# Splitting each trip's running bucket counts in the edge sort into two half-trips with separate carries, on the tensor and scalar engines

A Trainium2 kernel in raw Bass, reviewed for correctness before it was run.

## The reference

~~~python
import numpy as np
import jax
import jax.numpy as jnp
def _softmax(x, axis=-1):
    return jax.nn.softmax(x, axis=axis)
def _gelu(x):
    return jax.nn.gelu(x, approximate=True)
def _silu(x):
    return jax.nn.silu(x)
def _sigmoid(x):
    return jax.nn.sigmoid(x)
def _layernorm(x, axis=-1, eps=1e-05):
    m = jnp.mean(x, axis=axis, keepdims=True)
    v = jnp.var(x, axis=axis, keepdims=True)
    return (x - m) / jnp.sqrt(v + eps)
def _scatter_add(tgt, idx, src, axis=0):
    return tgt.at[idx].add(src)
def _segment_sum(src, seg, n):
    return jax.ops.segment_sum(src, seg, n)
kernel_name = 'mk_gnn_resnorm_d1_gnn_r64_0eac73'
def setup_inputs(seed: int=0):
    np.random.seed(seed)
    _w = jnp.asarray
    def _rec_inputs():
        import jax
        import jax.numpy as jnp
        _gk = jax.random.key(seed)
        x = -0.000202 + 1 * jax.random.normal(jax.random.fold_in(_gk, 1), (100000, 128), jnp.float32)
        src = jax.random.randint(jax.random.fold_in(_gk, 2), (50000,), 0, 100000, jnp.int32)
        dst = jnp.minimum((100000 * jax.random.uniform(jax.random.fold_in(_gk, 3), (50000,)) ** 2.0).astype(jnp.int32), 99999)
        _o = jnp.argsort(dst, stable=True)
        src = src[_o]
        dst = dst[_o]
        return (x, src, dst)
    x, src, dst = _rec_inputs()
    def _L0_gnn_setup():
        import jax, jax.numpy as jnp
        import numpy as np
        N_NODES = 50000
        N_EDGES = 12500
        IN_CH = 128
        OUT_CH = 128
        key = jax.random.key(seed)
        k1, k2, k3, k4 = jax.random.split(key, 4)
        x = jax.random.normal(k1, (N_NODES, IN_CH), dtype=jnp.float32)
        edge_index = jax.random.randint(k2, (2, N_EDGES), 0, N_NODES, dtype=jnp.int64)
        W = jax.random.normal(k3, (OUT_CH, IN_CH), dtype=jnp.float32) / np.sqrt(IN_CH)
        b = jax.random.normal(k4, (OUT_CH,), dtype=jnp.float32) * 0.01
        agg_weight = jnp.ones((1,), dtype=jnp.float32)
        return {'x': x, 'edge_index': edge_index, 'W': W, 'b': b, 'agg_weight': agg_weight}
    _L0_gnn_all = _L0_gnn_setup()
    _L0_gnn_in = {k: v for k, v in _L0_gnn_all.items() if k in ('W', 'b', 'agg_weight')}
    del _L0_gnn_all
    return {'x': x, 'src': src, 'dst': dst, 'L0_gnn_W': _L0_gnn_in['W'], 'L0_gnn_b': _L0_gnn_in['b'], 'L0_gnn_agg_weight': _L0_gnn_in['agg_weight']}
def reference(x, src, dst, L0_gnn_W, L0_gnn_b, L0_gnn_agg_weight):
    import jax
    import jax.numpy as jnp
    def _L0_gnn_ref(x, edge_index, W, b, agg_weight):
        import jax, jax.numpy as jnp
        import numpy as np
        N_NODES = 50000
        N_EDGES = 12500
        IN_CH = 128
        OUT_CH = 128
        row, col = (edge_index[0], edge_index[1])
        messages = jnp.einsum('ei,oi->eo', x[col], W) + b
        out = jax.ops.segment_sum(messages * agg_weight, row, num_segments=x.shape[0])
        return out
    edge_index = jnp.stack([src, dst])
    x = _layernorm(x + _L0_gnn_ref(x, edge_index, L0_gnn_W, L0_gnn_b, L0_gnn_agg_weight), axis=-1)
    return x
_drawn_inputs = setup_inputs
def setup_inputs(seed=0):
    import zlib
    import numpy as np
    out = dict(_drawn_inputs(seed))
    spreads = {}
    factors = {'L0_gnn_b': 8.0}
    for name, (base, spread) in spreads.items():
        noise = np.random.default_rng([zlib.crc32(name.encode()), seed]).standard_normal(out[name].shape)
        drawn = base * np.exp(spread * noise) if base else spread * noise
        out[name] = jnp.asarray(drawn.astype(out[name].dtype))
    for name, factor in factors.items():
        out[name] = (out[name] * factor).astype(out[name].dtype)
    return out
~~~

## The kernel before

This version passed the check below.

Parts that the change does not touch are left out, as marked.

~~~python
import concourse.bass as bass
from concourse import mybir
from contextlib import ExitStack
def gnn_resnorm_kernel(nc, x, src, dst, W, b, agg_weight, hi_scratch, place_scratch, out, most=128):
    f32, i32 = mybir.dt.float32, mybir.dt.int32
    bf16, f16 = mybir.dt.bfloat16, mybir.dt.float16
    ALU, ACT, AX = mybir.AluOpType, mybir.ActivationFunctionType, mybir.AxisListType.X
    P = 128
    N, D = x.shape
    E = src.shape[0]
    GN = 4 * P
    G = N // GN
    PL = (N - G * GN) // 4
    GA = G + 1
    SPAN_G, LISTS = 4, 9
    SPAN_N = SPAN_G * GN
    SPAN_BITS = 11
    PERIODS = GA // SPAN_G
    NB = LISTS * PERIODS
    TAIL = 80
    FIRST = [-(-SPAN_N * k // LISTS) for k in range(LISTS + 1)]
    WIN = [(FIRST[k] - TAIL) % GN for k in range(LISTS)]
    WIDTH = [FIRST[k + 1] - FIRST[k] + TAIL for k in range(LISTS)]
    SW = max(WIDTH) + max(WIDTH) % 2
    TAIL_FROM = SPAN_N - LISTS * TAIL
    CLASS = [[k for k in range(LISTS) if max(FIRST[k] - TAIL, 0) // GN == u] for u in range(SPAN_G)]
    PARTS = []
    for u in range(SPAN_G):
        PARTS.append([])
        for k in range(LISTS + 1):
            start = FIRST[k] - TAIL
            lo, hi = max(start, u * GN), min(start + WIDTH[k % LISTS], (u + 1) * GN)
            if lo < hi:
                PARTS[u % SPAN_G].append((k, lo - start, hi - start, lo - u * GN))
    LO = 16
    LO_BITS = 4
    HI = 56
    NS = HI * LO // 2
    C = -(-E // P)
    BC = 16
    B = -(-C // BC)
    CA = B * BC
    KB = 4
    BY_PE = [10] * (B - 2) + [13, C - (B - 1) * BC]
    SCATTERS = C - sum(BY_PE)
    PAD = 1 << 17
    FULL = 1 << 30
    RING = 8
    R = 8
    RO = 4
    RX = 4
    EPS = 1e-5
    assert NS > NB and GA % SPAN_G == 0 and 1 << SPAN_BITS == SPAN_N and 1 << LO_BITS == LO and CA <= KB * P and GN == 512 and NB <= 512 and N <= 1 << 17
    ctx = ExitStack()
    with ctx:
        def sb(name, shape, dt=f32):
            return ctx.enter_context(nc.sbuf_tensor(name, shape, dt))
        def sem(name):
            return ctx.enter_context(nc.semaphore(name))
        def at_least(eng, s, count):
            if not isinstance(count, int) or count > 0:
                eng.wait_ge(s, count)
        ones = sb("ones", [P, P])
        ident = sb("ident", [P, P])
        earlier = sb("earlier", [P, P])
        later = sb("later", [P, P])
        ident_bf = sb("ident_bf", [P, P], bf16)
        not_earlier = sb("not_earlier", [P, 4, P], bf16)
        iota_nb = sb("iota_nb", [P, NB], f16)
        iota_win = sb("iota_win", [P, 2 * GN])
        iota_hi = sb("iota_hi", [P, HI, 2], bf16)
        part = sb("part", [P, 1])
        ones_deg = sb("ones_deg", [P, 2, P], bf16)
# ... lines 74 to 86 left out
        e2 = sb("e2", [P, KB, P], i32)
        pos = sb("pos", [P, KB, P], i32)
        chunk = sb("chunk", [P, KB, P], i32)
        bucket = sb("bucket", [P, KB, P], i32)
        word1 = sb("word1", [P, KB, P], i32)
        word2 = sb("word2", [P, KB, P], i32)
        hi_rows = sb("hi_rows", [P, KB, P], bf16)
        turn = sb("turn", [P, 5, KB, P])
        t_col = sb("t_col", [P, KB * P])
        hi_col = sb("hi_col", [P, KB * P], bf16)
        lo_col = sb("lo_col", [P, KB * P], bf16)
        word_col = sb("word_col", [P, KB * P, 2])
        w1_col, w2_col = word_col[:, :, 0], word_col[:, :, 1]
        ratio_col = sb("ratio_col", [P, KB * P])
        src_col = sb("src_col", [P, KB * P])
        dst_col = sb("dst_col", [P, KB * P])
        src_idx = sb("src_idx", [P, KB * P], i32)
        dst_idx = sb("dst_idx", [P, KB * P], i32)
        counts = sb("counts", [HI, LO])
        guard = sb("guard", [HI, LO])
        excess = sb("excess", [HI, LO // 2])
        excess_row = sb("excess_row", [1, NS])
        spill_row = sb("spill_row", [1, NS + 1])
        zero_row = sb("zero_row", [1, NS])
        spilled = sb("spilled", [HI, LO // 2])
        head_end = sb("head_end", [HI, LO // 2])
        origin = sb("origin", [P, LO], bf16)
        most_hi = sb("most_hi", [HI, 1])
        most_all = sb("most_all", [P, 1])
        over = sb("over", [P, 1], i32)
        before_now = sb("before_now", [P, 2, (BC + 1) * LO], bf16)
        own = sb("own", [P, BC, LO], bf16)
        place_at = sb("place_at", [P, BC])
        beyond = sb("beyond", [P, BC])
        slot = sb("slot", [P, 2, BC])
        t_now = sb("t_now", [P, 2, BC])
        place_row = sb("place_row", [P, B, BC], i32)
        linear = sb("linear", [P, BC])
        keep = sb("keep", [P, 1])
        dump = sb("dump", [P, B, BC])
        most_wide = sb("most_wide", [HI, P])
        scattered = sb("scattered", [P, NB, 2])
        turned = turn[:].rearrange("p a k r -> p (a k r)")
        tab1, tab2 = turned[:, 0:NB], turned[:, NB:2 * NB]
        emp, low4 = (turned[:, i * NB:(i + 1) * NB].bitcast(i32) for i in (2, 3))
        tabi = sb("tabi", [P, NB], i32)
        tabq = sb("tabq", [P, NB], i32)
        table = sb("table", [P, NB, 2], i32)
        now = sb("now", [P, RX, LISTS, 2], i32)
        xg = sb("xg", [P, RX, LISTS, D])
        with ExitStack() as sorting:
            def sort_sb(name, shape, dt):
                return sorting.enter_context(nc.sbuf_tensor(name, shape, dt))
            oh_lo = sort_sb("oh_lo", [P, B, BC // 2, LO, 2], bf16)
            oh_hi = sort_sb("oh_hi", [P, B, BC // 2, HI, 2], bf16)
            hi_row = sort_sb("hi_row", [P, 2, BC * P], bf16)
            oh_hiT = sort_sb("oh_hiT", [P, 2, BC * P], bf16)
            same_hi = sort_sb("same_hi", [P, 2, 4, P], bf16)
            oh_t = sort_sb("oh_t", [P, RING, NB], bf16)
            oh_s1 = sort_sb("oh_s1", [P, RING, P], bf16)
            oh_s2 = sort_sb("oh_s2", [P, RING, P], bf16)
# ... lines 148 to 174 left out
        bank = [ctx.enter_context(nc.psum_tensor(f"bank{i}", [P, 512], f32)) for i in range(8)]
        TABLES = bank[0:2]
        PREFIX = bank[2:4]
        SORT = bank[4:6]
        SAME = bank[6:8]
        AGG, OUT, DEG = bank[0:2], bank[2:4] + bank[6:8], bank[4:6]
# ... lines 181 to 208 left out
        s_hiT = sem("s_hiT")
        s_prefix = sem("s_prefix")
        s_bnow = sem("s_bnow")
        s_same = sem("s_same")
        s_samec = sem("s_samec")
        s_q = sem("s_q")
        s_own = sem("s_own")
        s_place_at = sem("s_place_at")
# ... lines 217 to 271 left out
        def part_of(k, quarter):
# ... lines 273 to 275 left out
            return cuts[quarter], cuts[quarter + 1]
        def hi_of(k, i):
            return oh_hi[:, k, i // 2, :, i % 2]
        def lo_of(k, i):
            return oh_lo[:, k, i // 2, :, i % 2]
        def before_tile(k, i):
# ... lines 282 to 291 left out
        def _(sp):
# ... lines 293 to 303 left out
            sp.dma_start(w_sb[:], W).then_inc(s_w, 16)
            sp.dma_start(b_bc[:], b.rearrange("(o d) -> o d", o=1).broadcast_to([P, D])).then_inc(s_w, 16)
            sp.dma_start(aw[:], agg_weight.rearrange("(o d) -> o d", o=1).broadcast_to([P, 1])).then_inc(s_w, 16)
            sp.wait_ge(s_rows, 1)
            sp.dma_start(hi_scratch.rearrange("(k r p) -> r k p", r=P, p=P), hi_rows[:]).then_inc(s_scratch, 16)
            sp.wait_ge(s_scratch, 16)
            def load_rows(k):
                at_least(sp, s_hiT, k - 1)
                sp.dma_start(hi_row[:, k % 2], hi_scratch[k * (BC * P):(k + 1) * (BC * P)].rearrange(
                    "(o n) -> o n", o=1).broadcast_to([P, BC * P])).then_inc(s_hrow[k % 2], 16)
            load_rows(0)
            load_rows(1)
# ... lines 316 to 318 left out
            sp.wait_ge(s_excess, 1)
            sp.dma_start(excess_row[:].rearrange("o (h c) -> o h c", h=HI), excess[:]).then_inc(s_excess_row, 16)
            sp.wait_ge(s_spill, 2)
            sp.dma_start(spilled[:], spill_row[:, 0:NS].rearrange("o (h c) -> o h c", h=HI)).then_inc(s_spilled, 16)
            for k in range(2, B):
                load_rows(k)
# ... lines 325 to 342 left out
            with sp.Else():
                sp.wait_ge(s_place, C - SCATTERS)
                def load(g, u, n, period, m, mn):
                    at_least(sp, s_h, g - R + 1)
                    if g == G:
                        sp.dma_start(xt[0:PL, u], x[G * GN:N, :].rearrange("(p j) d -> p j d", j=4)).then_inc(s_x[u], 16)
# ... lines 349 to 362 left out
        def _(pool):
# ... lines 364 to 366 left out
            nc.gpsimd.memset(scattered[:], 0.0).then_inc(s_blank, 1)
            nc.gpsimd.iota(iota_hi[:], [[1, HI], [0, 2]], base=0, channel_multiplier=0,
                           allow_small_or_imprecise_dtypes=True).then_inc(s_const, 1)
            nc.gpsimd.iota(part[:], [[0, 1]], base=0, channel_multiplier=1,
                           allow_small_or_imprecise_dtypes=True).then_inc(s_const, 1)
            pool.wait_ge(s_made, 1)
            nc.gpsimd.affine_select(out=ident[:], in_=ones[:], compare_op=ALU.is_equal, fill=0.0, base=0,
# ... lines 374 to 378 left out
            nc.gpsimd.iota(iota_nb[:], [[1, NB]], base=0, channel_multiplier=0,
                           allow_small_or_imprecise_dtypes=True).then_inc(s_const, 1)
            nc.gpsimd.iota(iota_win[:].rearrange("p (a n) -> p a n", a=2), [[0, 2], [1, GN]], base=0, channel_multiplier=0,
                           allow_small_or_imprecise_dtypes=True).then_inc(s_const, 1)
            nc.gpsimd.memset(eps[:], EPS).then_inc(s_const, 1)
            nc.gpsimd.memset(guard[:], float(P)).then_inc(s_made, 1)
            pool.wait_ge(s_made, 2)
            nc.gpsimd.affine_select(out=guard[:], in_=guard[:], compare_op=ALU.is_equal, fill=0.0, base=-2 * NB,
                                    pattern=[[1, LO]], channel_multiplier=LO).then_inc(s_const, 1)
            nc.gpsimd.iota(dump[:].rearrange("p k c -> p (k c)"), [[P, CA]], base=P * NB, channel_multiplier=1,
                           allow_small_or_imprecise_dtypes=True).then_inc(s_const, 1)
            nc.gpsimd.memset(ones_deg[:], 0.0).then_inc(s_zeroed, 1)
            pool.wait_ge(s_zeroed, 1)
# ... lines 392 to 394 left out
            nc.gpsimd.memset(origin[:], 0.0).then_inc(s_const, 1)
            nc.gpsimd.memset(before_now[:], 0.0).then_inc(s_const, 1)
            pool.wait_ge(s_const, 15)
            pool.wait_ge(s_cvt, 6)
# ... lines 399 to 402 left out
            for k in range(B - 1):
                pool.wait_ge(s_row, k + 1)
                pool.nop(nofuse=True)
                for i in range(BY_PE[k], BC):
                    nc.gpsimd.indirect_dma_start(
# ... lines 408 to 412 left out
            with pool.If(flag):
# ... lines 414 to 418 left out
                with pool.Fori(0, C) as c:
                    pool.wait_ge(z_now, 2 * c + 2)
                    pool.nop(nofuse=True)
                    nc.gpsimd.indirect_dma_start(
                        out=xg1[:], out_offset=None, in_=x, in_offset=bass.IndirectOffsetOnAxis(ap=now_dst[:], axis=0),
                        bounds_check=last_node, oob_is_err=False).then_inc(z_xg, 16)
                    nc.gpsimd.indirect_dma_start(
                        out=hg[:], out_offset=None, in_=out, in_offset=bass.IndirectOffsetOnAxis(ap=now_src[:], axis=0),
                        bounds_check=last_node, oob_is_err=False).then_inc(z_hg, 16)
                    pool.wait_ge(z_hnew, c + 1)
                    pool.nop(nofuse=True)
                    nc.gpsimd.indirect_dma_start(
                        out=out, out_offset=bass.IndirectOffsetOnAxis(ap=widx[:], axis=0), in_=msg[:], in_offset=None,
                        bounds_check=last_node, oob_is_err=False).then_inc(z_scat, 16)
                    pool.wait_ge(z_scat, c * 16 + 16)
                    pool.nop(nofuse=True)
            with pool.Else():
                pool.wait_ge(s_clean, 1)
                def gather(g, u, n, period, m, mn):
                    if u % SPAN_G == 0:
                        pool.wait_ge(s_idx, period + 1)
                        pool.nop(nofuse=True)
                    for k in CLASS[u % SPAN_G]:
                        nc.gpsimd.indirect_dma_start(
# ... lines 443 to 445 left out
                rounds([(gather, 0)])
        @block.tensor
        def _(pe):
            pe.wait_ge(s_const, 4)
            pe.wait_ge(s_w, 48)
            nc.tensor.transpose(bank[7][:, 0:P], w_sb[:], ident[:]).then_inc(s_cols, 1)
            def turn_rows(to, rows):
                for k in range(KB):
                    last = nc.tensor.transpose(to[:, k * P:(k + 1) * P], rows[:, k, :], ident[:])
                last.then_inc(s_cols, 1)
            pe.wait_ge(s_rows, 3)
            turn_rows(bank[1], turn[:, 1])
            turn_rows(bank[2], turn[:, 2])
            for k in range(B):
                pe.wait_ge(s_ohk, k + 1)
                for i in range(BC):
                    last = nc.tensor.matmul(SORT[0][0:HI, 0:LO], hi_of(k, i), lo_of(k, i),
                                            start=(k == 0 and i == 0), stop=(k == B - 1 and i == BC - 1),
                                            skip_group_check=True)
            last.then_inc(s_hist, 1)
            pe.wait_ge(s_rows, 7)
            turn_rows(bank[0], turn[:, 0])
            turn_rows(bank[3], word1[:].bitcast(f32))
            turn_rows(bank[2], word2[:].bitcast(f32))
            turn_rows(bank[6], turn[:, 3])
            turn_rows(bank[1], turn[:, 4])
            pe.wait_ge(s_zero, 1)
            pe.wait_ge(s_cvt, 6)
            def count(k, q, place_some):
                hot = lambda i: oh_hiT[:, q, i * P:(i + 1) * P]
                def prefix():
                    at_least(pe, s_bnow, k - 1)
                    for i in range(BC):
                        left = BC - i
                        nc.tensor.matmul(PREFIX[q][0:HI, (i + 1) * LO:(BC + 1) * LO].rearrange("h (c l) -> h c l", l=LO),
                                         hi_of(k, i), lo_of(k, i).unsqueeze(1).broadcast_to([P, left, LO]),
                                         start=(i == 0), stop=False, skip_group_check=True)
                    if k:
                        pe.wait_ge(s_bnow, k)
                        carried = before_now[:, 1 - q, BC * LO:(BC + 1) * LO]
                    else:
                        pe.wait_ge(s_origin, 2)
                        carried = origin[:]
                    nc.tensor.matmul(PREFIX[q][0:HI, 0:(BC + 1) * LO].rearrange("h (c l) -> h c l", l=LO),
                                     ident_bf[:, 0:HI], carried.unsqueeze(1).broadcast_to([P, BC + 1, LO]),
                                     start=False, stop=True, skip_group_check=True).then_inc(s_prefix, 1)
                def same(c):
                    at_least(pe, s_samec, k * 4 + (c - 1))
                    nc.tensor.matmul(SAME[c % 2][:], ident_bf[:], not_earlier[:].rearrange("p c e -> p (c e)"),
                                     start=True, stop=False, skip_group_check=True)
                    for j in range(4):
                        last = nc.tensor.matmul(SAME[c % 2][:, j * P:(j + 1) * P], hot(4 * c + j), hot(4 * c + j),
                                                start=False, stop=True, skip_group_check=True)
                    last.then_inc(s_same, 1)
                def add(c):
                    pe.wait_ge(s_samec, k * 4 + (c + 1))
                    for j in range(4):
                        i = 4 * c + j
                        ranks = SORT[q][:, i * LO:(i + 1) * LO]
                        nc.tensor.matmul(ranks, hot(i), before_now[:, q, i * LO:(i + 1) * LO], start=True, stop=False,
                                         skip_group_check=True)
                        last = nc.tensor.matmul(ranks, same_hi[:, c % 2, j], lo_of(k, i), start=False, stop=True,
                                                skip_group_check=True)
                    return last
                if k:
                    prefix()
                pe.wait_ge(s_hiT, k + 1)
                same(0)
                same(1)
                if k == 0:
                    prefix()
                    pe.wait_ge(s_mx, 1)
                    nc.tensor.matmul(SORT[1][:, 0:HI], most_wide[:], ident[0:HI, 0:HI], start=True, stop=True).then_inc(s_mxT, 1)
                place_some(*part_of(k, 0))
                pe.wait_ge(s_bnow, k + 1)
                at_least(pe, s_own, k - 1)
                if k == 1:
                    pe.wait_ge(s_over, 1)
                add(0)
                same(2)
                add(1)
                same(3)
                place_some(*part_of(k, 1))
                add(2)
                add(3).then_inc(s_q, 1)
                place_some(*part_of(k, 2))
            def place(k, q, lo, hi):
                for i in range(lo, hi):
                    no = before_tile(k, i)
                    pe.wait_ge(s_oh, 2 * no + 2)
                    pe.wait_ge(s_oh2, no + 1)
                    for w, hot in ((0, oh_s1[:, no % RING]), (1, oh_s2[:, no % RING])):
                        last = nc.tensor.matmul(TABLES[w][:, 0:NB], hot, oh_t[:, no % RING], start=(no == 0),
                                                stop=False, skip_group_check=True)
                    last.then_inc(s_place, 1)
            lagging(count, place)
            pe.wait_ge(s_over, 1)
            flag = pe.value_load(over[0:1, 0:1], min_val=0, max_val=1)
            with pe.If(flag):
                pe.wait_ge(s_dec1, 1)
                pe.wait_ge(s_dec2, 1)
                with pe.Fori(0, C) as c:
                    pe.wait_ge(z_xg, 16 * c + 16)
                    nc.tensor.transpose(pT, xg1[:], ident[:]).then_inc(z_pT, 1)
                    pe.wait_ge(z_xgT, 2 * c + 2)
                    nc.tensor.matmul(pR, ones[:], diag[:], start=True, stop=True)
                    nc.tensor.matmul(pM, xgT[:], wT[:], start=True, stop=True).then_inc(z_msg_ps, 1)
                    pe.wait_ge(z_msg, c + 1)
                    pe.wait_ge(z_eq, c + 1)
                    nc.tensor.matmul(pC, eq[:], msg[:], start=True, stop=True).then_inc(z_comb, 1)
            with pe.Else():
                pe.wait_ge(s_dec1, 1)
                pe.wait_ge(s_dec2, 1)
                def aggregate(g, u, n, period, m, mn):
# ... lines 560 to 570 left out
                    else:
                        m1 = (m + 1) % RX
                        pe.wait_ge(s_first[m1], 16 * mn + (32 if m1 == 0 else 16))
                        pe.wait_ge(s_sel, LISTS * period + LISTS + 1)
                    sums, counts_of = AGG[q], DEG[g // 2 % 2]
                    lists = [((m + k // LISTS) % RX, (m + k // LISTS) % 2, k % LISTS, slice(lo, hi), slice(at, at + hi - lo))
                             for k, lo, hi, at in parts]
                    at_least(pe, s_aggc, g - 1)
                    for i, (ring, half, k, cols, nodes) in enumerate(lists):
                        last = nc.tensor.matmul(sums[:, nodes], xg[:, ring, k], sel[:, half, k, cols],
                                                start=(i == 0), stop=(i == len(lists) - 1), skip_group_check=True)
                    last.then_inc(s_sum, 1)
                    if q == 0:
                        at_least(pe, s_degc, g // 2 - 1)
                    for i, (ring, half, k, cols, nodes) in enumerate(lists):
                        last = nc.tensor.matmul(counts_of[:, nodes], ones_deg[:, q], selh[:, half, k, cols],
                                                start=(q == 0 and i == 0), stop=(q == 1 and i == len(lists) - 1),
                                                skip_group_check=True)
                    last.then_inc(s_agg, 1)
                def project(g, u, n, period, m, mn):
                    pe.wait_ge(s_aggc, g + 1)
                    pe.wait_ge(s_degc, g // 2 + 1)
                    at_least(pe, s_h, g - 3)
                    q = u % 2
                    nodes = [slice(j * P, (j + 1) * P) for j in range(4)]
                    for j in range(4):
                        nc.tensor.matmul(OUT[u % RO][:, nodes[j]], aggT[:, u % RO, nodes[j]], wT[:], start=(j == 0), stop=False,
                                         skip_group_check=True)
                    for j in range(4):
                        last = nc.tensor.matmul(OUT[u % RO][:, nodes[j]], deg[:, g // 2 % 2, nodes[j]], b3[:, q], start=False, stop=True,
                                                skip_group_check=True)
                    last.then_inc(s_out, 1)
                rounds([(aggregate, 0), (project, 2)])
        @block.vector
        def _(dve):
# ... lines 606 to 610 left out
            V = nc.vector
            LSR, LSL, AND, OR, XOR = (ALU.logical_shift_right, ALU.logical_shift_left, ALU.bitwise_and,
# ... lines 613 to 626 left out
            V.tensor_scalar(e0[:], bucket[:], LO_BITS, None, LSR)
            after(V.tensor_scalar(e1[:], bucket[:], LO - 1, None, AND))
            V.tensor_copy(hi_rows[:], e0[:]).then_inc(s_rows, 1)
            V.tensor_copy(turn[:, 1], e0[:]).then_inc(s_rows, 1)
# ... lines 631 to 637 left out
            for k in range(B):
                cols = slice(k * BC, (k + 1) * BC)
                pairs = lambda column, width: column[:, cols].rearrange("p (c two) -> p c two", two=2).unsqueeze(2).broadcast_to(
                    [P, BC // 2, width, 2])
                digits = lambda width: iota_hi[:, 0:width].unsqueeze(1).broadcast_to([P, BC // 2, width, 2])
                V.tensor_tensor(oh_lo[:, k], pairs(lo_col, LO), digits(LO), ALU.is_equal)
                V.tensor_tensor(oh_hi[:, k], pairs(hi_col, HI), digits(HI), ALU.is_equal).then_inc(s_ohk, 1)
            dve.wait_ge(s_dst, 48)
            V.tensor_scalar(e2[:], dst_rows[:], 4, 16, LSR, LSL)
# ... lines 647 to 652 left out
            V.tensor_copy(turn[:, 4], dst_rows[:]).then_inc(s_rows, 1)
            V.tensor_copy(ident_bf[:], ident[:])
            V.tensor_scalar(not_earlier[:], later[:].unsqueeze(1).broadcast_to([P, 4, P]), -1.0, None, ALU.add
                            ).then_inc(s_zero, 1)
            V.memset(spill_row[:, 0:1], 0.0).then_inc(s_spill, 1)
# ... lines 658 to 662 left out
            dve.wait_ge(s_hist, 1)
            after(V.tensor_tensor(counts[:], SORT[0][0:HI, 0:LO], guard[:], ALU.add))
            heads, tails = (counts[:].rearrange("h (c two) -> h c two", two=2)[:, :, i] for i in range(2))
            V.scalar_tensor_tensor(excess[:], heads, -float(P), tails, ALU.add, ALU.add).then_inc(s_excess, 1)
# ... lines 667 to 688 left out
            after(V.tensor_reduce(most_hi[:], head_end[:], AX, ALU.max))
            V.tensor_scalar(most_wide[:], ones[0:HI], most_hi[:], None, ALU.mult).then_inc(s_mx, 1)
            def rank(k, q, hots_some):
                if k > 1:
                    dve.wait_ge(s_hrow[q], 16 * (k // 2) + 16)
                    dve.wait_ge(s_q, k - 1)
                    V.tensor_scalar(oh_hiT[:, q], hi_row[:, q], part[:], None, ALU.is_equal).then_inc(s_hiT, 1)
                if k == 0:
# ... lines 697 to 703 left out
                if k == 1:
                    after(V.reciprocal(ratio_col[:, early:], w1_col[:, early:]))
                    V.tensor_tensor(ratio_col[:, early:], w2_col[:, early:], ratio_col[:, early:], ALU.mult
                                    ).then_inc(s_ratio, 1)
                dve.wait_ge(s_q, k + 1)
                V.tensor_tensor(own[:].rearrange("p (c two) l -> p c two l", two=2),
                                SORT[q][:, 0:BC * LO].rearrange("p (c two l) -> p c two l", two=2, l=LO),
# ... lines 711 to 726 left out
            def spread(k, q, lo, hi):
                dve.wait_ge(s_slot, 2 * k + 2)
                for i in range(lo, hi):
                    no = before_tile(k, i)
                    at_least(dve, s_place, no - RING + 1)
                    V.tensor_scalar(oh_s1[:, no % RING], iota_nb[:, 0:P], slot[:, q, i:i + 1],
                                    w1_col[:, k * BC + i:k * BC + i + 1], ALU.is_equal, ALU.mult).then_inc(s_oh, 1)
# ... lines 734 to 758 left out
            with dve.If(flag):
# ... lines 760 to 783 left out
                def layernorm(p, g):
# ... lines 785 to 789 left out
                    dve.wait_ge(z_var, 5 * g + 2)
                    V.tensor_tensor(hh, hh, st[0:p, 1, :].unsqueeze(2).broadcast_to([p, 4, D]), ALU.subtract
                                    ).then_inc(z_var, 1)
                    dve.wait_ge(z_var, 5 * g + 3)
# ... lines 794 to 800 left out
                    dve.wait_ge(z_std, 2 * g + 2)
                    V.tensor_tensor(hh, hh, st[0:p, 2, :].unsqueeze(2).broadcast_to([p, 4, D]), ALU.mult
                                    ).then_inc(z_norm, 1)
                with dve.Fori(0, G) as g:
                    layernorm(P, g)
                layernorm(PL, G)
            with dve.Else():
# ... lines 808 to 811 left out
                def fetch(g, u, n, period, m, mn):
                    if u % SPAN_G == 0 and not (g < RX * SPAN_G):
                        at_least(dve, s_agg, g - (RX - 1) * SPAN_G)
                        V.tensor_copy(now[:, m].rearrange("p k w -> p (k w)"),
                                      table[:, bass.ds(period * LISTS, LISTS)].rearrange("p k w -> p (k w)")
                                      ).then_inc(s_idx, 1)
                def select(g, u, n, period, m, mn):
                    dve.wait_ge(s_idx, period + 1)
                    at_least(dve, s_agg, g - (SPAN_G + 2))
                    for k in CLASS[u % SPAN_G]:
                        V.tensor_scalar(sel[:, m % 2, k, 0:WIDTH[k]], iota_win[:, WIN[k]:WIN[k] + WIDTH[k]],
                                        now[:, m, k, 1:2], None, ALU.is_equal).then_inc(s_sel, 1)
                def add_x(g, u, n, period, m, mn):
                    dve.wait_ge(s_out, g + 1)
                    dve.wait_ge(s_x[u], 16 * n + 16)
                    at_least(dve, s_y, 4 * g - 4 * R + 4)
                    V.scalar_tensor_tensor(h[:, u].rearrange("p j d -> p (j d)"), OUT[u % RO][:], aw[:],
                                           xt[:, u].rearrange("p j d -> p (j d)"), ALU.mult, ALU.add).then_inc(s_h, 1)
                def moments(g, u, n, period, m, mn):
                    dve.wait_ge(s_h, g + 1)
                    for j in range(4):
                        V.bn_stats(stats[:, u, j], h[:, u, j]).then_inc(s_stats, 1)
                def combine(g, u, n, period, m, mn):
                    dve.wait_ge(s_stats, 4 * g + 4)
                    dve.nop(nofuse=True)
                    for j in range(4):
                        V.bn_aggr(mv[:, u, j], stats[:, u, j]).then_inc(s_mv, 1)
                def invert(g, u, n, period, m, mn):
                    dve.wait_ge(s_std, g + 1)
                    V.reciprocal(rstd[:, u], std[:, u]).then_inc(s_rstd, 1)
                def recentre(g, u, n, period, m, mn):
                    dve.wait_ge(s_rstd, 2 * g + 1)
                    V.scalar_tensor_tensor(shift[:, u], mv[:, u, :, 0], -1.0, rstd[:, u], ALU.mult, ALU.mult
                                           ).then_inc(s_rstd, 1)
                rounds([(fetch, 0), (add_x, 13), (select, 7), (moments, 13), (invert, 14), (combine, 13),
                             (recentre, 14)])
        @block.scalar
        def _(act):
            act.wait_ge(s_cols, 1)
            nc.scalar.copy(wT[:], bank[7][:, 0:P]).then_inc(s_cvt, 1)
            for turned_back, (column, turned) in enumerate(((t_col[:], bank[0]), (w1_col, bank[3]), (w2_col, bank[2]),
                                                            (src_col[:], bank[6]), (dst_col[:], bank[1]))):
                act.wait_ge(s_cols, 4 + turned_back)
                nc.scalar.copy(column, turned[:]).then_inc(s_cvt, 1)
            def clip(k, q, scale_some):
                act.wait_ge(s_prefix, k + 1)
                at_least(act, s_q, k - 1)
                nc.scalar.copy(before_now[0:HI, q], PREFIX[q][0:HI, 0:(BC + 1) * LO]).then_inc(s_bnow, 1)
                def same(c):
                    act.wait_ge(s_same, k * 4 + (c + 1))
                    nc.scalar.activation(same_hi[:, c % 2].rearrange("p j e -> p (j e)"), SAME[c % 2][:], ACT.Relu
                                         ).then_inc(s_samec, 1)
                scale_some(*part_of(k, 0))
                same(0)
                same(1)
                scale_some(*part_of(k, 1))
                same(2)
                same(3)
                scale_some(*part_of(k, 2))
            def second_word(k, q, lo, hi):
                act.wait_ge(s_ratio, 1 if k < 4 else 2)
                for i in range(lo, hi):
                    no = before_tile(k, i)
                    act.wait_ge(s_oh, 2 * no + 1)
                    at_least(act, s_place, no - RING + 1)
                    nc.scalar.activation(oh_s2[:, no % RING], oh_s1[:, no % RING], ACT.Copy, scale=ratio_col[:, k * BC + i:k * BC + i + 1]
                                         ).then_inc(s_oh2, 1)
            lagging(clip, second_word)
            act.wait_ge(s_place, C - SCATTERS)
            nc.scalar.copy(tab2, TABLES[1][:, 0:NB]).then_inc(s_dec2, 1)
            act.wait_ge(s_over, 1)
            flag = act.value_load(over[0:1, 0:1], min_val=0, max_val=1)
            with act.If(flag):
                def root(p, g):
                    act.wait_ge(z_var, 5 * g + 5)
                    nc.scalar.activation(st[0:p, 3, :], st[0:p, 0, :], ACT.Sqrt).then_inc(z_std, 1)
                with act.Fori(0, G) as g:
                    root(P, g)
                root(PL, G)
            with act.Else():
                def keep_sums(g, u, n, period, m, mn):
                    act.wait_ge(s_sum, g + 1)
                    at_least(act, s_out, g - 3)
                    nc.scalar.copy(aggT[:, u % RO], AGG[u % 2][:]).then_inc(s_aggc, 1)
                    if u % 2:
                        act.wait_ge(s_agg, g + 1)
                        nc.scalar.copy(deg[:, g // 2 % 2], DEG[g // 2 % 2][:]).then_inc(s_degc, 1)
                def spread_of(g, u, n, period, m, mn):
                    act.wait_ge(s_mv, 4 * g + 4)
                    nc.scalar.activation(std[:, u], mv[:, u, :, 1], ACT.Sqrt, bias=eps[:]).then_inc(s_std, 1)
                def normalise(g, u, n, period, m, mn):
                    act.wait_ge(s_rstd, 2 * g + 2)
                    at_least(act, s_st[u], 16 * n)
                    for j in range(4):
                        nc.scalar.activation(y[:, u, j], h[:, u, j], ACT.Identity, bias=shift[:, u, j:j + 1],
                                             scale=rstd[:, u, j:j + 1]).then_inc(s_y, 1)
                rounds([(keep_sums, 0), (spread_of, 3), (normalise, 4)])
_INS = ['x', 'src', 'dst', 'L0_gnn_W', 'L0_gnn_b', 'L0_gnn_agg_weight']
def kernel(**inputs):
# ... lines 911 to 913 left out
    from concourse.bass_utils import run_bass_kernel_spmd as _run
    nc = _bacc.Bacc("TRN2", target_bir_lowering=False, num_devices=1)
    arrays, args = {}, []
    for name in _INS:
        a = _np.ascontiguousarray(inputs[name])
        arrays[f"in_{name}"] = a
        args.append(nc.dram_tensor(f"in_{name}", a.shape, _mybir.dt.from_np(a.dtype), kind="ExternalInput").ap())
    slots = 4 * 128 * 128
    args.append(nc.dram_tensor("hi_scratch", (slots,), _mybir.dt.bfloat16, kind="Internal").ap())
    args.append(nc.dram_tensor("place_scratch", (128 * (441 + 400), 2), _mybir.dt.float32, kind="Internal").ap())
    args.append(nc.dram_tensor("out_0", inputs['x'].shape, _mybir.dt.float32, kind="ExternalOutput").ap())
# ... lines 925 to 928 left out
~~~

## The change

The running count per bucket, built in PSUM for 16 edge columns at a time, is now built as two groups of 8 columns. Each group has its own carry matmul and its own copy to `before_now`. The triangular prefix matmuls stream fewer columns, and the first ranks (`add(0)`, `add(1)`) can start once the first half has been copied. The second half's matmuls are issued early, so that the tensor engine works while the scalar engine copies the first half out.

~~~diff
--- before.py
+++ after.py
@@ -37,8 +37,9 @@
     HI = 56
     NS = HI * LO // 2
     C = -(-E // P)
     BC = 16
+    HC = BC // 2
     B = -(-C // BC)
     CA = B * BC
     KB = 4
     BY_PE = [10] * (B - 2) + [13, C - (B - 1) * BC]
@@ -113,9 +114,9 @@
         origin = sb("origin", [P, LO], bf16)
         most_hi = sb("most_hi", [HI, 1])
         most_all = sb("most_all", [P, 1])
         over = sb("over", [P, 1], i32)
-        before_now = sb("before_now", [P, 2, (BC + 1) * LO], bf16)
+        before_now = sb("before_now", [P, 2, 2, (HC + 1) * LO], bf16)
         own = sb("own", [P, BC, LO], bf16)
         place_at = sb("place_at", [P, BC])
         beyond = sb("beyond", [P, BC])
         slot = sb("slot", [P, 2, BC])
@@ -472,23 +473,30 @@
             pe.wait_ge(s_zero, 1)
             pe.wait_ge(s_cvt, 6)
             def count(k, q, place_some):
                 hot = lambda i: oh_hiT[:, q, i * P:(i + 1) * P]
-                def prefix():
-                    at_least(pe, s_bnow, k - 1)
-                    for i in range(BC):
-                        left = BC - i
-                        nc.tensor.matmul(PREFIX[q][0:HI, (i + 1) * LO:(BC + 1) * LO].rearrange("h (c l) -> h c l", l=LO),
-                                         hi_of(k, i), lo_of(k, i).unsqueeze(1).broadcast_to([P, left, LO]),
-                                         start=(i == 0), stop=False, skip_group_check=True)
-                    if k:
-                        pe.wait_ge(s_bnow, k)
-                        carried = before_now[:, 1 - q, BC * LO:(BC + 1) * LO]
+                def prefix(half):
+                    if half == 0:
+                        at_least(pe, s_bnow, 2 * (k - 1))
+                    sums = PREFIX[q][0:HI, half * (HC + 1) * LO:(half + 1) * (HC + 1) * LO]
+                    for i in range(HC):
+                        left = HC - i
+                        nc.tensor.matmul(sums[:, (i + 1) * LO:(HC + 1) * LO].rearrange("h (c l) -> h c l", l=LO),
+                                         hi_of(k, half * HC + i), lo_of(k, half * HC + i).unsqueeze(1).broadcast_to([P, left, LO]),
+                                         start=(half == 0 and i == 0), stop=False, skip_group_check=True)
+                def carry(half):
+                    sums = PREFIX[q][0:HI, half * (HC + 1) * LO:(half + 1) * (HC + 1) * LO]
+                    if half == 1:
+                        pe.wait_ge(s_bnow, 2 * k + 1)
+                        carried = before_now[:, q, 0, HC * LO:(HC + 1) * LO]
+                    elif k:
+                        pe.wait_ge(s_bnow, 2 * k)
+                        carried = before_now[:, 1 - q, 1, HC * LO:(HC + 1) * LO]
                     else:
                         pe.wait_ge(s_origin, 2)
                         carried = origin[:]
-                    nc.tensor.matmul(PREFIX[q][0:HI, 0:(BC + 1) * LO].rearrange("h (c l) -> h c l", l=LO),
-                                     ident_bf[:, 0:HI], carried.unsqueeze(1).broadcast_to([P, BC + 1, LO]),
+                    nc.tensor.matmul(sums.rearrange("h (c l) -> h c l", l=LO),
+                                     ident_bf[:, 0:HI], carried.unsqueeze(1).broadcast_to([P, HC + 1, LO]),
                                      start=False, stop=True, skip_group_check=True).then_inc(s_prefix, 1)
                 def same(c):
                     at_least(pe, s_samec, k * 4 + (c - 1))
                     nc.tensor.matmul(SAME[c % 2][:], ident_bf[:], not_earlier[:].rearrange("p c e -> p (c e)"),
@@ -501,32 +509,36 @@
                     pe.wait_ge(s_samec, k * 4 + (c + 1))
                     for j in range(4):
                         i = 4 * c + j
                         ranks = SORT[q][:, i * LO:(i + 1) * LO]
-                        nc.tensor.matmul(ranks, hot(i), before_now[:, q, i * LO:(i + 1) * LO], start=True, stop=False,
+                        nc.tensor.matmul(ranks, hot(i), before_now[:, q, i // HC, i % HC * LO:(i % HC + 1) * LO], start=True, stop=False,
                                          skip_group_check=True)
                         last = nc.tensor.matmul(ranks, same_hi[:, c % 2, j], lo_of(k, i), start=False, stop=True,
                                                 skip_group_check=True)
                     return last
                 if k:
-                    prefix()
+                    prefix(0)
+                    carry(0)
                 pe.wait_ge(s_hiT, k + 1)
                 same(0)
                 same(1)
                 if k == 0:
-                    prefix()
+                    prefix(0)
+                    carry(0)
                     pe.wait_ge(s_mx, 1)
                     nc.tensor.matmul(SORT[1][:, 0:HI], most_wide[:], ident[0:HI, 0:HI], start=True, stop=True).then_inc(s_mxT, 1)
+                prefix(1)
                 place_some(*part_of(k, 0))
-                pe.wait_ge(s_bnow, k + 1)
+                carry(1)
                 at_least(pe, s_own, k - 1)
                 if k == 1:
                     pe.wait_ge(s_over, 1)
                 add(0)
                 same(2)
                 add(1)
                 same(3)
                 place_some(*part_of(k, 1))
+                pe.wait_ge(s_bnow, 2 * k + 2)
                 add(2)
                 add(3).then_inc(s_q, 1)
                 place_some(*part_of(k, 2))
             def place(k, q, lo, hi):
@@ -853,18 +865,22 @@
                                                             (src_col[:], bank[6]), (dst_col[:], bank[1]))):
                 act.wait_ge(s_cols, 4 + turned_back)
                 nc.scalar.copy(column, turned[:]).then_inc(s_cvt, 1)
             def clip(k, q, scale_some):
-                act.wait_ge(s_prefix, k + 1)
-                at_least(act, s_q, k - 1)
-                nc.scalar.copy(before_now[0:HI, q], PREFIX[q][0:HI, 0:(BC + 1) * LO]).then_inc(s_bnow, 1)
+                def before(half):
+                    act.wait_ge(s_prefix, 2 * k + half + 1)
+                    at_least(act, s_q, k - 1)
+                    nc.scalar.copy(before_now[0:HI, q, half], PREFIX[q][0:HI, half * (HC + 1) * LO:(half + 1) * (HC + 1) * LO]
+                                   ).then_inc(s_bnow, 1)
                 def same(c):
                     act.wait_ge(s_same, k * 4 + (c + 1))
                     nc.scalar.activation(same_hi[:, c % 2].rearrange("p j e -> p (j e)"), SAME[c % 2][:], ACT.Relu
                                          ).then_inc(s_samec, 1)
+                before(0)
                 scale_some(*part_of(k, 0))
                 same(0)
                 same(1)
+                before(1)
                 scale_some(*part_of(k, 1))
                 same(2)
                 same(3)
                 scale_some(*part_of(k, 2))
~~~

## The check

The check is the build for the chip, then a run in the instruction-level simulator with its race detector on. The run must end, and the outputs must be finite and agree with the reference within bounds. The ways it can end:

A. it passes
B. a data race: two accesses to the same memory (SBUF, PSUM or DRAM) that nothing orders, a PSUM bank conflict among them
C. a semaphore race: a wait that different increments can meet, or an increment or clear that is not ordered with a wait and can change what the wait sees
D. deadlock or hang: instructions wait on each other for ever, whether the build finds the cycle, the simulator stops, or the run times out
E. NaN or inf turns up in an output or on the way
F. wrong values: finite, but they differ from the reference by more than the check allows
G. a read of memory that was never written or still holds another tile's data, or an access out of bounds
H. the build refuses the kernel: no space, an operand or instruction that the hardware rules do not allow, or a check of the builder such as low-precision accumulation
I. the chip stops the program with an error

## The review, before the run

**PREFIX banks (highest risk).** Each trip uses one bank, `PREFIX[q]`. Half 0 takes fp32 columns 0..143 and half 1 takes 144..287. Both halves lie in the same 2 KiB bank and on the same partitions 0..55, that is quadrants 0 and 1.

The tensor engine's order for k >= 1 is `prefix(0)`, `carry(0)`, `same(0)`, `same(1)`, `prefix(1)`, `place_some`, `carry(1)`. `carry(0)` raises `s_prefix` to 2k+1. That releases `before(0)` on the scalar engine, which reads `PREFIX[q][0:HI, 0:144]` and raises `s_bnow` to 2k+1.

The first tensor-engine wait for that value is `pe.wait_ge(s_bnow, 2 * k + 1)`, inside `carry(1)`. The eight matmuls of `prefix(1)` come before it. Their only PREFIX guard, `at_least(pe, s_bnow, 2 * (k - 1))`, sits under `if half == 0` and concerns trip k-2.

Other waits that might order the two:
- `s_hiT >= k+1` comes from the vector engine and says nothing of the copy.
- `same(1)` waits for `s_samec >= 4k`, which is the scalar engine's `same(3)` of trip k-1. That precedes `before(0)` of trip k in the scalar queue, so it does not cover it.
- At k = 0, `s_mx` comes from the vector engine and is equally silent. There only one transpose matmul stands between `carry(0)` and `prefix(1)`.

So the scalar engine's read of half 0 and the tensor engine's write of half 1 are unordered in every trip. The columns are disjoint, but the Trainium skill's "PSUM — Partial Sum Buffer" page says that two engines on one bank and quadrant collide even at disjoint columns. It gives the rule of guarding by bank, not by address.

The old code had no such pair: all matmuls on the bank preceded the single copy, and the next use of that bank waited for the copy. The other PSUM hand-offs shown (`SAME`, `SORT`, `AGG`, `DEG`, `OUT`) are also guarded by whole bank.

**Second direction.** `carry(1)` waits for `before(0)`, so it is safe. `before(1)` waits for `s_prefix >= 2k+2`. The next tensor-engine write to that bank is in trip k+2 and waits for `s_bnow >= 2k+2`. Both are safe.

**Written bits.** Only the first matmul of half 0 has `start=True`, and it clears the bits of the whole bank. Half 1's first matmul therefore overwrites columns 160..287, and `carry(1)` overwrites 144..159 and adds to the rest. The values are right. The 288 columns fit in 512.

**before_now.** The shape [P, 2, 2, 144] is fully zeroed by the existing memset, so the identity matmul over 128 partitions reads no unwritten bytes. `add(0)` and `add(1)` use i = 0..7, in half 0, after the wait for 2k+1. `add(2)` and `add(3)` use half 1 after `2 * k + 2`. Overwriting slot q at trip k waits for `s_q >= k-1`, which covers the readers of trip k-2. The carry read from `before_now[:, 1 - q, 1, ...]` is ordered by `s_prefix` in the trip that overwrites it.

**Counts.** `s_prefix` and `s_bnow` each rise by 2 per trip. All visible waits are rescaled, and each semaphore has one incrementing engine.

**Deadlock.** `before(0)` needs only `carry(0)`. `place_some` part 0 needs scalar work that follows `before(0)`. `before(1)` needs `carry(1)`, which comes after that. Part 1 follows `before(1)` on the scalar engine and `same(3)` on the tensor engine. No cycle is found.

**Numerics and indices.** The carry after 8 columns goes through the same bf16 rounding that those prefix values already had. `i % HC * LO` parses as intended, and the broadcast shapes [P, left, LO] match the outputs.

**Least trusted place.** `prefix(1)` is issued before any wait on the copy of half 0. The remaining doubt is whether the detector flags disjoint columns of one bank. If it compares only bytes, the values are right and the run passes.

Chances: A 0.17, B 0.74, C 0.02, D 0.02, E 0.01, F 0.01, G 0.01, H 0.01, I 0.01.

Forecast: B.

## The result

The version failed with a data race.

~~~text
PsumBankConflict: PSUM bank conflict (core 0): PE WRITE(bank2) and the earlier Activation READ(bank2) both use PSUM bank 2, partitions 0-31, and nothing orders them: the earlier instruction is Activation instruction #7 and engine PE is only synchronized with Activation instructions through #6. Two engines may not access one 2048-byte PSUM bank within the same 32-partition quadrant at the same time, reads included and whether or not their bytes overlap (here partitions 0-55 on Activation and 0-55 on PE): the bank is one single-ported RAM per partition and the hardware does not arbitrate. On trn2 the NEFF runs to completion and NRT reports TRAINIUM_NC_ERROR_TYPE_PSUM_COLLISION (NRT_EXEC_COMPLETED_WITH_ERR, code 1004), a colliding read can return corrupted data and a colliding Activation or DVE write is mostly dropped; measured for every pairing of a PE write, an Activation read or write and a DVE read or write in one block, clean across quadrants and across banks. Order the two with a semaphore wait, or put them on different banks. (neuron-cc's scheduler fences such pairs, in a pass concourse does not run; Tile serializes the accesses to each PSUM bank.)
Prior Instruction I-16955 : ACT TensorCopy wait:S[s_prefix]>=1 out=[dt.bfloat16@before_now_set:[[576, 56], [1, 144]]] in=[dt.float32@bank2_set:[[512, 56], [1, 144]]]  update:S[s_bnow]++1
Current Instruction I-3408 :  PE Matmult out=[dt.float32@bank2_set+160:[[512, 56], [1, 128]]] in=[dt.bfloat16@oh_lo_set+128:[[6400, 128], [0, 8], [2, 16]], dt.bfloat16@oh_hi_set+448:[[22400, 128], [2, 56]]] start_tensor_calc=False stop_tensor_calc=False tile_size=(128, 64) tile_position=(0, 0) 
~~~

## The repair

A later version passed the same check. Against the failing version:

~~~diff
--- before.py
+++ after.py
@@ -469,28 +469,27 @@
             turn_rows(bank[3], word1[:].bitcast(f32))
             turn_rows(bank[2], word2[:].bitcast(f32))
             turn_rows(bank[6], turn[:, 3])
             turn_rows(bank[1], turn[:, 4])
             pe.wait_ge(s_zero, 1)
             pe.wait_ge(s_cvt, 6)
             def count(k, q, place_some):
                 hot = lambda i: oh_hiT[:, q, i * P:(i + 1) * P]
                 def prefix(half):
-                    if half == 0:
-                        at_least(pe, s_bnow, 2 * (k - 1))
-                    sums = PREFIX[q][0:HI, half * (HC + 1) * LO:(half + 1) * (HC + 1) * LO]
+                    at_least(pe, s_bnow, 2 * k + half - 1)
+                    sums = PREFIX[half][0:HI, 0:(HC + 1) * LO]
                     for i in range(HC):
                         left = HC - i
                         nc.tensor.matmul(sums[:, (i + 1) * LO:(HC + 1) * LO].rearrange("h (c l) -> h c l", l=LO),
                                          hi_of(k, half * HC + i), lo_of(k, half * HC + i).unsqueeze(1).broadcast_to([P, left, LO]),
-                                         start=(half == 0 and i == 0), stop=False, skip_group_check=True)
+                                         start=(i == 0), stop=False, skip_group_check=True)
                 def carry(half):
-                    sums = PREFIX[q][0:HI, half * (HC + 1) * LO:(half + 1) * (HC + 1) * LO]
+                    sums = PREFIX[half][0:HI, 0:(HC + 1) * LO]
                     if half == 1:
                         pe.wait_ge(s_bnow, 2 * k + 1)
                         carried = before_now[:, q, 0, HC * LO:(HC + 1) * LO]
                     elif k:
                         pe.wait_ge(s_bnow, 2 * k)
                         carried = before_now[:, 1 - q, 1, HC * LO:(HC + 1) * LO]
                     else:
                         pe.wait_ge(s_origin, 2)
                         carried = origin[:]
@@ -863,20 +862,19 @@
             nc.scalar.copy(wT[:], bank[7][:, 0:P]).then_inc(s_cvt, 1)
             for turned_back, (column, turned) in enumerate(((t_col[:], bank[0]), (w1_col, bank[3]), (w2_col, bank[2]),
                                                             (src_col[:], bank[6]), (dst_col[:], bank[1]))):
                 act.wait_ge(s_cols, 4 + turned_back)
                 nc.scalar.copy(column, turned[:]).then_inc(s_cvt, 1)
             def clip(k, q, scale_some):
                 def before(half):
                     act.wait_ge(s_prefix, 2 * k + half + 1)
                     at_least(act, s_q, k - 1)
-                    nc.scalar.copy(before_now[0:HI, q, half], PREFIX[q][0:HI, half * (HC + 1) * LO:(half + 1) * (HC + 1) * LO]
-                                   ).then_inc(s_bnow, 1)
+                    nc.scalar.copy(before_now[0:HI, q, half], PREFIX[half][0:HI, 0:(HC + 1) * LO]).then_inc(s_bnow, 1)
                 def same(c):
                     act.wait_ge(s_same, k * 4 + (c + 1))
                     nc.scalar.activation(same_hi[:, c % 2].rearrange("p j e -> p (j e)"), SAME[c % 2][:], ACT.Relu
                                          ).then_inc(s_samec, 1)
                 before(0)
                 scale_some(*part_of(k, 0))
                 same(0)
                 same(1)
                 before(1)
~~~

## Which parts matter

Each of these was run through the same check:

- only the part of the repair at lines 478 to 480 (from `if half == 0:`) of the failing version: failed with a data race ("PsumBankConflict: PSUM bank conflict (core 0): Activation READ(bank3) and the earlier PE WRITE(bank3) both use PSUM bank 3, partitions 0-31, and nothing orders them: the earlier instruction is PE instruction #527 and engine Activation is only synchronized with PE instructions through #509. Two engines may not access one 2048-byte PSUM bank within the same 32-partition quadrant at the same time, reads included and whether or not their bytes overlap (here partitions 0-55 on PE and 0-55 on Activation): the bank is one single-ported RAM per partition and the")
- only the part of the repair at lines 485 to 487 (from `start=(half == 0 and i == 0), stop=False, skip_group_check=True)`) of the failing version: failed with a data race, as before
- only the part of the repair at lines 872 to 873 (from `nc.scalar.copy(before_now[0:HI, q, half], PREFIX[q][0:HI, half * (HC +`) of the failing version: failed with a data race, as before
- the repair without its part at lines 478 to 480 (from `if half == 0:`) of the failing version: failed with a data race, as before
- the repair without its part at lines 872 to 873 (from `nc.scalar.copy(before_now[0:HI, q, half], PREFIX[q][0:HI, half * (HC +`) of the failing version: failed with a data race ("PsumBankConflict: PSUM bank conflict (core 0): Activation READ(bank3) and the earlier PE WRITE(bank3) both use PSUM bank 3, partitions 0-31, and nothing orders them: the earlier instruction is PE instruction #527 and engine Activation is only synchronized with PE instructions through #509. Two engines may not access one 2048-byte PSUM bank within the same 32-partition quadrant at the same time, reads included and whether or not their bytes overlap (here partitions 0-55 on PE and 0-55 on Activation): the bank is one single-ported RAM per partition and the")

## Why

**The fault.** `prefix(1)` writes the PSUM bank that the scalar engine is copying half 0 out of, and nothing orders the two. Both halves are slices of one bank:

`sums = PREFIX[q][0:HI, half * (HC + 1) * LO:(half + 1) * (HC + 1) * LO]`

The only guard in `prefix`, `at_least(pe, s_bnow, 2 * (k - 1))`, stands under `if half == 0:` and concerns trip k-2.

**The message counted out.**
- `PREFIX = bank[2:4]`, so `PREFIX[0]` is bank2.
- The matmul writes from column 160 = 144 + 16, 128 columns wide, which is 8 groups of 16. That is half 1 with i = 0.
- Its operands confirm this. In `oh_hi` one pair of columns spans 112 elements, so offset 448 is pair 4, column 8 of trip 0. In `oh_lo` a pair spans 32, so 128 is column 8 too.
- The copy waits for `S[s_prefix]>=1` and reads 144 columns from column 0. It is `before(0)` of trip 0.
- The scalar engine's first six copies raise `s_cvt`, and `before(0)` is the seventh. The tensor engine's `pe.wait_ge(s_cvt, 6)` gives the message's "through #6".
- After `carry(0)` releases the copy, the tensor engine waits only for `s_mx` from the vector engine, transposes `most_wide`, and starts `prefix(1)`. Its first wait for the copy, `pe.wait_ge(s_bnow, 2 * k + 1)`, is inside the later `carry(1)`.

The columns are disjoint, but the conflict is judged by bank and quadrant.

**The repair.** `PREFIX[half]` puts half 0 in bank2 and half 1 in bank3, so the copy of half 0 and `prefix(1)` use different banks. This is a cure, and it keeps the overlap.

The bank change must be made on both engines:
- Without lines 478 to 480, `prefix(1)` stays on bank2 in trip 0 and the first conflict returns.
- Without lines 872 to 873, the scalar engine still reads `PREFIX[q]`. In trip 1 that is bank3, where `prefix(1)` now writes.

The run of lines 478 to 480 alone gives the same bank3 message. Counting tensor instructions, and taking trip 0 to place nothing, `carry(0)` of trip 1 is #509. Two `same` calls (10) and `prefix(1)` (8) end at #527, the two numbers that the message names.

**Lines that do not remove the race.** In lines 485 to 487, `start=(i == 0)` follows from the split. Half 1 now has its own bank, whose bits half 0's first matmul no longer clears, and that bank holds earlier transposes and sums. The `carry` line puts the carry in the bank of its sums. Alone, these lines leave the failure as it was. The repair without them is not run; wrong values would be expected.

The new wait `2 * k + half - 1` names the right copies, but it appears redundant. The wait for `2 * k + 2` before `add(2)` already gives the tensor engine 2k before trip k. The runs do not separate it from the bank line beside it.

**Not settled.** The run stopped in trip 0, so the failing version's values were never compared. A wait for `2 * k + 1` before `prefix(1)` should also order the pair, at the cost of the overlap (not run).

## On a chip

It can do harm on a chip: the Trainium skill's "PSUM — Partial Sum Buffer" page says that a tensor-engine write and a scalar-engine read in one bank and quadrant collide even at disjoint columns, with error 1004 and mostly wrong data in the read. Here the read fills `before_now`, so ranks and places of edges could be corrupted. Whether the two really overlap in time in a given run is not shown.

## The review in hindsight

The review was right in letter, lines and cause. The deciding step was to write out the tensor engine's order and look for the first wait on the half-0 copy: "The eight matmuls of `prefix(1)` come before it." It then closed the other waits that might have ordered the pair (`s_hiT`, `s_samec`, `s_mx`) one by one, and noted that at k = 0 only one transpose stands between. That is the place and trip the tool named.

The second step that mattered was to treat disjoint columns as a conflict, by the bank rule, where a check by bytes would have passed the pair. The one doubt it kept, whether the detector judges by bank, is answered by the message: "whether or not their bytes overlap".

Its findings on values, written bits and numerics were not tested on this version, because the run stopped first. No real flaw shows in the part that was tested.

## What to carry to other kernels

When one PSUM result is split into pieces so that an engine can copy the first while the tensor engine builds the next, check the pieces by bank and quadrant. Disjoint columns of one bank in the same quadrant still need a semaphore wait, or the pieces need different banks. A guard that was right for a whole-bank hand-off may no longer cover the new, earlier read, so find the first wait on that read in the writer's program order. When moving a piece to another bank, move writer and reader together, and give each bank's group its own `start`.
